# Four linear-attention transformer layers followed by a ternary-weight feed-forward block

A Trainium2 kernel in raw Bass, and a series of changes to it. Each change is traced through the code, then its result is given.

The kernel keeps 4096 tokens of width 128 in SBUF and runs four layers over two batches as eight calls of `step`, six of them inside `Fori(0, LAYERS - 1)`. A step does the attention and up-projection of one batch and, when `left` is true, the down-projection and second norm of the batch of the step before. The tensor engine writes every product into one of four two-bank PSUM tiles: in a step the position of a key in `ORDER` modulo `RING` picks the tile, and `free` waits for the reader of the preceding entry of that slot, passing over entries that are `None` or, within the step, absent; a `v2` entry of the step before gets no wait. The scalar engine computes exponentials, Gelu and squares, the vector engine sums and norms, and GpSimd low parts and partial sums; counting semaphores order all of them. After the steps, `TURNS` drives the tail with the outer norms and the ternary block.

## The inputs

The reference program's inputs, by name, type and shape:

~~~text
L0_attn_x: float32 [2, 2048, 128]
L0_attn_Wq: float32 [4, 128, 128]
L0_attn_bq: float32 [4, 128]
L0_attn_Wk: float32 [4, 128, 128]
L0_attn_bk: float32 [4, 128]
L0_attn_Wv: float32 [4, 128, 128]
L0_attn_bv: float32 [4, 128]
L0_attn_Wo: float32 [4, 128, 128]
L0_attn_bo: float32 [4, 128]
L0_attn_ln1_s: float32 [4, 128]
L0_attn_ln1_b: float32 [4, 128]
L0_attn_W1: float32 [4, 128, 512]
L0_attn_b1: float32 [4, 512]
L0_attn_W2: float32 [4, 512, 128]
L0_attn_b2: float32 [4, 128]
L0_attn_ln2_s: float32 [4, 128]
L0_attn_ln2_b: float32 [4, 128]
L0_ffn_W_fc: float32 [512, 128]
L0_ffn_ln_w: float32 [512]
L0_ffn_ln_b: float32 [512]
L0_ffn_W_proj: float32 [128, 512]
~~~

## The kernel

This version passes the check below. Parts that the changes do not touch are left out, as marked.

~~~python
from contextlib import ExitStack
import concourse.bass as bass
from concourse import mybir
P = 128
LAYERS = 4
BATCHES = 2
SEQ = 2048
TOKENS = BATCHES * SEQ
BANK = 512
PAIR = 2 * BANK
PAIRS = TOKENS // PAIR
PAIRS_PER_BATCH = PAIRS // BATCHES
FF = 512
FT = FF // P
ROW = 128
ROWS_PER_PAIR = PAIR // ROW
ROWS = PAIRS_PER_BATCH * ROWS_PER_PAIR
STEPS = LAYERS * BATCHES
LOW = 32
ZEPS = 1e-6
BLOCK_EPS = 1e-6
OUTER_EPS = 1e-5
F32 = mybir.dt.float32
F32R = mybir.dt.float32r
I32 = mybir.dt.int32
ALU = mybir.AluOpType
ACT = mybir.ActivationFunctionType
AX = mybir.AxisListType
WQ, WK, WV, WO, W1, W2 = 0, P, 2 * P, 3 * P, 4 * P, 4 * P + FF
PAR = W2 + FF
BQ, BK, BV, BO, LN1S, LN1B = range(6)
B2, LN2S, LN2B = range(3)
NATT, NOUT = 6, 3
LAYER_COLS = PAR + NATT + NOUT + FT
QKV = 3 * P
RSQRT_STEPS = 9
FOLD_STEPS = 7
RING = 4
ORDER = [("k", 0), ("v", 0), ("q", 0), ("k", 1), ("v", 1), ("q", 1), ("f", 0), ("fold", 0), ("o", 0), ("o", 1),
         ("f", 1), ("c1", 0), ("c2", 0), ("c1", 1), None, ("v1", 0), ("v1", 1), ("r1", 0),
         None, ("r1", 1), ("h", 0, 0), None, ("h", 0, 1), None, ("h", 0, 2), ("h", 0, 3), ("c2", 1), ("r2", 0),
         ("h", 1, 0), ("v2", 1), ("h", 1, 1), ("h", 1, 2), ("h", 1, 3), None, None, ("r2", 1)]
assert len(ORDER) % RING == 0
OF_STEP_BEFORE = ("f", "c2", "v2", "r2")
HIDDEN = [[("h", p, j) for j in range(FT)] for p in range(PAIRS)]
TURNS = [("f2", 2), ("f2+", 2), ("cx", 0), ("cx", 1), ("f2", 3), ("f2+", 3), ("vx", 0), ("c2", 2), ("c2", 3),
         ("rx", 0), ("rx", 1), ("v2", 1)] + HIDDEN[0] + HIDDEN[1]
TURNS += [("r2", 2), ("r2", 3), ("f", 0), ("f+", 0), ("cx", 2), ("cx", 3), ("g", 0), ("vx", 1), ("g", 1), ("f", 1),
          ("rx", 2), ("rx", 3), ("f+", 1), ("rf", 0)] + HIDDEN[2]
TURNS += [("rf", 1)] + HIDDEN[3] + [("cz", 0), ("g", 2), ("f", 2), ("f+", 2), ("rf", 2), ("g", 3), ("f", 3), ("f+", 3)]
TURNS += [("rf", 3), ("cz", 1), ("vz", 0), ("cz", 2), ("cz", 3), ("rz", 0), ("rz", 1), ("vz", 1), ("rz", 2), ("rz", 3)]
LAST = [key for key in TURNS if key[0][-1] != "+"]
def build(nc, x_in, layers_in, fc_in, proj_in, ffn_ln_in, out):
    with ExitStack() as ctx:
        def sb(name, shape, dt=F32):
            return ctx.enter_context(nc.sbuf_tensor(name, shape, dt))
        def sem(name):
            return ctx.enter_context(nc.semaphore(name))
        x = sb("x", [P, TOKENS])
        xh = sb("xh", [P, TOKENS], F32R)
        xl = sb("xl", [P, TOKENS], F32R)
        y = sb("y", [P, TOKENS])
        s = y
        yc = sb("yc", [P, TOKENS])
        h = sb("h", [P, 2, FT * PAIR])
        sq1 = sb("sq1", [P, 2, PAIR])
        sq2 = sb("sq2", [P, 2, PAIR])
        a1 = sb("a1", [P, 2, PAIR])
        a2 = sb("a2", [P, 2, PAIR])
        kw = sb("kw", [P, 2, PAIR])
        qw = sb("qw", [P, 2, PAIR])
        kk = sb("kk", [P, 2, PAIR])
        raw = sb("raw", [P, LAYER_COLS])
        wh = sb("wh", [P, QKV + FF], F32R)
# ... lines 75 to 85 left out
        fold = sb("fold", [P, FOLD_STEPS])
        bias_o = sb("bias_o", [P, 1])
        vv = sb("vv", [ROWS, ROW])
        tf = sb("tf", [ROWS, ROW])
# ... lines 90 to 108 left out
        tile = [ctx.enter_context(nc.psum_tensor(f"tile{n}", [P, PAIR], F32)) for n in range(RING)]
# ... lines 110 to 112 left out
        const_ready, zero_ready, g_part = (sem(n) for n in ("const_ready", "zero_ready", "g_part"))
        k_mm, v_mm, q_mm, fold_mm, o_mm, h_mm, f_mm, gam_mm, cb_mm, pw_mm, rf_mm, g_mm = (
            sem(n) for n in ("k_mm", "v_mm", "q_mm", "fold_mm", "o_mm", "h_mm", "f_mm", "gam_mm", "cb_mm", "pw_mm",
                             "rf_mm", "g_mm"))
        k_neg, k_exp, q_exp, s_ln, s_ready, o_once, o_ready, f_ready, h_ready, g_sq, p_out = (
            sem(n) for n in ("k_neg", "k_exp", "q_exp", "s_ln", "s_ready", "o_once", "o_ready", "f_ready", "h_ready",
                             "g_sq", "p_out"))
        att_ready, w_hi, w_lo, w1_hi, w1_lo, w2_ready, b_ready = (
            sem(n) for n in ("att_ready", "w_hi", "w_lo", "w1_hi", "w1_lo", "w2_ready", "b_ready"))
        k_round, k_ready, kv_ready, q_neg, q_round, q_max, folded, bias_ready = (
            sem(n) for n in ("k_round", "k_ready", "kv_ready", "q_neg", "q_round", "q_max", "folded", "bias_ready"))
        tern_step, gam_step, s_sum, moment, y_step = (
            sem(n) for n in ("tern_step", "gam_step", "s_sum", "moment", "y_step"))
# ... lines 126 to 131 left out
        def cols(n, p):
            return slice(n * SEQ + p * PAIR, n * SEQ + (p + 1) * PAIR)
        def bank_cols(n, p, at, width):
            return slice(n * SEQ + p * PAIR + at, n * SEQ + p * PAIR + at + width)
        def ge(eng, sem, value):
            if not isinstance(value, int) or value > 0:
                eng.wait_ge(sem, value)
        def slot_of(key):
            return ORDER.index(key) % RING
        def last_slot_of(key):
            return LAST.index(key) % RING
# ... lines 143 to 167 left out
        def _(sp):
            def load_x(p):
                sp.dma_start(x[:, p * PAIR:(p + 1) * PAIR], x_in[:, p * PAIR:(p + 1) * PAIR]).then_inc(x_loaded[p], 16)
            sp.dma_start(raw[:, 0:W1], layers_in[0][:, 0:W1]).then_inc(att_in, 16)
            sp.dma_start(raw[:, PAR:], layers_in[0][:, PAR:]).then_inc(att_in, 16)
# ... lines 173 to 186 left out
            for p in range(PAIRS):
                sp.wait_ge(x_norm["z"], p + 1)
                sp.dma_start(out[:, p * PAIR:(p + 1) * PAIR], x[:, p * PAIR:(p + 1) * PAIR]).then_inc(stored, 16)
            sp.wait_ge(stored, 16 * PAIRS)
        @block.gpsimd
        def _(pool):
# ... lines 193 to 219 left out
            def low_sums(n, done):
                for p in range(PAIRS_PER_BATCH):
                    c = cols(n, p)
                    pool.wait_ge(y_hi["2"], done + p + 1)
                    pool.tensor_tensor(xl[:, c], y[:, c], xh[:, c].bitcast(F32), ALU.subtract).then_inc(y_lo["2"], 1)
            def low_parts(n, t):
                low_sums(n, 2 * (t - 1))
                for p in range(PAIRS_PER_BATCH):
                    pool.wait_ge(x_new["2"], 2 * (t - 1) + p + 1)
                    pool.tensor_tensor(xl[:, cols(n, p)], x[:, cols(n, p)], xh[:, cols(n, p)].bitcast(F32),
                                       ALU.subtract).then_inc(x_lo["2"], 1)
# ... lines 231 to 235 left out
            for p in range(PAIRS):
                pool.wait_ge(h_ready, 2 * FT * STEPS + p * FT + 2)
                if p >= 2:
                    pool.wait_ge(g_mm, 2 * (p - 1))
                pool.tensor_tensor(kw[:, p % 2, :], h[:, p % 2, 0:PAIR], h[:, p % 2, PAIR:2 * PAIR],
                                   ALU.add).then_inc(g_part, 1)
                for j in range(2, FT):
                    pool.wait_ge(h_ready, 2 * FT * STEPS + p * FT + j + 1)
                    pool.wait_ge(g_part, p * (FT - 1) + j - 1)
                    pool.tensor_tensor(kw[:, p % 2, :], kw[:, p % 2, :], h[:, p % 2, j * PAIR:(j + 1) * PAIR],
                                       ALU.add).then_inc(g_part, 1)
        @block.scalar
        def _(act):
            def squares(k, slot, n, p, done, reuse=None):
                act.wait_ge(c_mm[k], done + 1)
                if reuse is not None:
                    act.wait_ge(var_mm[k], reuse)
                act.activation(squares_of[k][:, p, :], tile[slot][:, :], ACT.Square).then_inc(sq_ready[k], 1)
                act.activation(yc[:, cols(n, p)], tile[slot][:, :], ACT.Copy).then_inc(yc_ready[k], 1)
            def step(t, n, layer, attend=True, left=True):
                def exps(p):
                    m = 2 * t + p
                    act.wait_ge(k_mm, m + 1)
                    act.activation(kw[:, p, :], tile[slot_of(("k", p))][:, :], ACT.Relu, bias=minus_b[:, 1:2],
                                   scale=-1.0).then_inc(k_neg, 1)
                    act.wait_ge(k_neg, m + 1)
                    act.activation(kw[:, p, :], kw[:, p, :], ACT.Exp, scale=-1.0).then_inc(k_exp, 1)
                    act.wait_ge(q_mm, m + 1)
                    act.activation(qw[:, p, :], tile[slot_of(("q", p))][:, :], ACT.Relu, bias=minus_b[:, 0:1],
                                   scale=-1.0).then_inc(q_neg, 1)
                    act.wait_ge(q_neg, m + 1)
                    act.activation(qw[:, p, :], qw[:, p, :], ACT.Exp, scale=-1.0).then_inc(q_exp, 1)
                def shares(p):
                    act.wait_ge(folded, t * FOLD_STEPS + 3)
                    act.wait_ge(q_max, 2 * t + p + 1)
                    act.activation(s[:, cols(n, p)], s[:, cols(n, p)], ACT.Ln, bias=1.0,
                                   scale=fold[:, 2:3]).then_inc(s_ln, 1)
                def shares_out(p):
                    act.wait_ge(s_ln, 2 * t + p + 1)
                    act.activation(s[:, cols(n, p)], s[:, cols(n, p)], ACT.Exp, scale=-1.0).then_inc(s_ready, 1)
                if attend:
                    act.preload_act_table_set("natural_log_exp_and_others")
                    act.wait_ge(b_ready, 2 * (layer + 1))
                    exps(0)
                    exps(1)
                    shares(0)
                    shares_out(0)
                    shares(1)
                    shares_out(1)
                def fed(p):
                    act.wait_ge(f_mm, 2 * (t - 1) + p + 1)
                    act.activation(a2[:, p, :], tile[slot_of(("f", p))][:, :], ACT.Gelu_apprx_tanh,
                                   bias=outp[:, B2:B2 + 1]).then_inc(f_ready, 1)
                def up(p, js):
                    for j in js:
                        act.wait_ge(h_mm, 2 * FT * t + p * FT + j + 1)
                        act.activation(h[:, p, j * PAIR:(j + 1) * PAIR], tile[slot_of(("h", p, j))][:, :],
                                       ACT.Gelu_apprx_tanh, bias=b1[:, j:j + 1]).then_inc(h_ready, 1)
                if left:
                    fed(0)
                if attend:
                    act.wait_ge(bias_ready, t + 1)
                    for p in range(2):
                        act.wait_ge(o_mm, 2 * t + p + 1)
                        act.activation(a1[:, p, :], tile[slot_of(("o", p))][:, :], ACT.Gelu_apprx_tanh,
                                       bias=bias_o[:, 0:1]).then_inc(o_once, 1)
                        act.wait_ge(o_once, 2 * t + p + 1)
                        act.activation(a1[:, p, :], a1[:, p, :], ACT.Gelu_apprx_tanh).then_inc(o_ready, 1)
                squares("1", slot_of(("c1", 0)), n, 0, 2 * t)
                if left:
                    squares("2", slot_of(("c2", 0)), 1 - n, 0, 2 * (t - 1))
                squares("1", slot_of(("c1", 1)), n, 1, 2 * t + 1)
                def first_high(p, at, width, turn):
                    c = bank_cols(n, p, at, width)
                    act.wait_ge(x_norm["1"], 3 * t + turn + 1)
                    act.activation(xh[:, c], yc[:, c], ACT.Identity, bias=att[:, LN1B:LN1B + 1]).then_inc(x_hi["1"], 1)
                if left:
                    fed(1)
                if attend:
                    first_high(0, 0, BANK, 0)
                    first_high(0, BANK, BANK, 1)
                    first_high(1, 0, PAIR, 2)
                    up(0, range(FT))
                if left:
                    squares("2", slot_of(("c2", 1)), 1 - n, 1, 2 * (t - 1) + 1)
                if attend:
                    up(1, range(FT))
            step(0, 0, 0, left=False)
            with act.Fori(0, LAYERS - 1) as i:
                step(2 * i + 1, 1, i)
                step(2 * i + 2, 0, i + 1)
            step(STEPS - 1, 1, LAYERS - 1)
            def last_fed(p):
                m = 2 * STEPS - PAIRS + p
                act.wait_ge(f_mm, m + 1)
                act.activation(a2[:, p % 2, :], tile[last_slot_of(("f2", p))][:, :], ACT.Gelu_apprx_tanh,
                               bias=outp[:, B2:B2 + 1]).then_inc(f_ready, 1)
            def last_squares(k, p):
                first = 2 * STEPS - PAIRS if k == "2" else 0
                squares(k, last_slot_of((f"c{k}", p)), p // 2, p % 2, first + p, 1 if k != "2" and p >= 2 else None)
            def last_hidden(p):
                q = p % 2
                for j in range(FT):
                    act.wait_ge(h_mm, 2 * FT * STEPS + p * FT + j + 1)
                    if p >= 2 and j == 0:
                        act.wait_ge(f_mm, 2 * STEPS + p - 1)
                        act.wait_ge(g_part, (p - 1) * (FT - 1))
                    act.activation(h[:, q, j * PAIR:(j + 1) * PAIR], tile[last_slot_of(("h", p, j))][:, :],
                                   ACT.Gelu).then_inc(h_ready, 1)
            def hidden_squares(p):
                q = p % 2
                if p >= 2:
                    act.wait_ge(s_sum, (p - 1) * (FT - 1))
                    act.wait_ge(g_mm, 2 * (p - 1))
                for j, square in enumerate((a1, qw, kk, a2)):
                    act.wait_ge(h_ready, 2 * FT * STEPS + p * FT + j + 1)
                    act.activation(square[:, q, :], h[:, q, j * PAIR:(j + 1) * PAIR], ACT.Square).then_inc(g_sq, 1)
            def projected(p):
                act.wait_ge(f_mm, 2 * STEPS + p + 1)
                act.activation(yc[:, cols(p // 2, p % 2)], tile[last_slot_of(("f", p))][:, :], ACT.Copy).then_inc(p_out, 1)
# ... lines 356 to 380 left out
        def _(dve):
# ... lines 382 to 409 left out
            def normed(k, c, rstd, pairs, done, scale, shift=None, parts=None):
                dve.wait_ge(r_mm[k], pairs)
                dve.wait_ge(yc_ready[k], pairs)
                dve.scalar_tensor_tensor(x[:, c], yc[:, c], scale, rstd, ALU.mult, ALU.mult).then_inc(x_norm[k], 1)
                dve.wait_ge(x_norm[k], done + 1)
                if parts is not None:
                    dve.tensor_scalar(xh[:, c], x[:, c], 0.0 if shift is None else shift, None, ALU.add).then_inc(x_hi[k], 1)
                    dve.wait_ge(x_hi[k], parts + 1)
                if shift is not None:
                    dve.tensor_scalar(x[:, c], x[:, c], shift, None, ALU.add).then_inc(x_new[k], 1)
            def split_sum(n, p, done):
                dve.wait_ge(y_ready["2"], done + 1)
                dve.tensor_copy(xh[:, cols(n, p)], y[:, cols(n, p)]).then_inc(y_hi["2"], 1)
            def split_low(k, c):
                dve.tensor_tensor(xl[:, c], x[:, c], xh[:, c].bitcast(F32), ALU.subtract).then_inc(x_lo[k], 1)
            def take_attention(layer):
                if isinstance(layer, int):
                    dve.wait_ge(att_in, 32)
                else:
                    dve.wait_ge(w_in, 16 * (layer + 1))
                dve.tensor_copy(wh[:, 0:QKV], raw[:, 0:QKV]).then_inc(w_hi, 1)
                dve.tensor_copy(att[:, :], raw[:, PAR:PAR + NATT]).then_inc(att_ready, 1)
                dve.tensor_copy(wo[:, :], raw[:, WO:WO + P]).then_inc(att_ready, 1)
                dve.wait_ge(w_hi, layer + 1)
                dve.tensor_tensor(wl[:, 0:QKV], raw[:, 0:QKV], wh[:, 0:QKV].bitcast(F32), ALU.subtract).then_inc(w_lo, 1)
                dve.wait_ge(att_ready, 2 * layer + 2)
                dve.tensor_scalar(minus_b[:, :], att[:, BQ:BK + 1], -1.0, None, ALU.mult).then_inc(b_ready, 1)
                dve.tensor_scalar(b_plus[:, :], att[:, BQ:BK + 1], 1.0, None, ALU.add).then_inc(b_ready, 1)
                dve.wait_ge(b_ready, 2 * (layer + 1))
            def take_up(layer):
                dve.wait_ge(w_in, 16 * (layer + 1))
                dve.tensor_copy(wh[:, QKV:], raw[:, W1:W1 + FF]).then_inc(w1_hi, 1)
                dve.wait_ge(w1_hi, layer + 1)
                dve.tensor_tensor(wl[:, QKV:], raw[:, W1:W1 + FF], wh[:, QKV:].bitcast(F32), ALU.subtract).then_inc(w1_lo, 1)
                dve.tensor_copy(b1[:, :], raw[:, PAR + NATT + NOUT:LAYER_COLS]).then_inc(w1_lo, 1)
            def take_down(layer):
                dve.tensor_copy(w2[:, :], raw[:, W2:W2 + FF]).then_inc(w2_ready, 1)
                dve.tensor_copy(outp[:, :], raw[:, PAR + NATT:PAR + NATT + NOUT]).then_inc(w2_ready, 1)
                dve.wait_ge(w2_ready, 2 * (layer + 1))
            def weight_means():
                dve.wait_ge(ffn_in, 48)
                for n, w in enumerate((fc, proj)):
                    dve.tensor_reduce(gam[:, n, 0:1], w, AX.X, ALU.add, apply_absolute_value=True).then_inc(gam_step, 1)
# ... lines 453 to 467 left out
            def scaled_projection():
                dve.wait_ge(cb_mm, 1)
                dve.tensor_copy(cb[:, :], tile[slot_of(("f", 1))][:, 0:1]).then_inc(gam_step, 1)
                for j in range(FT):
                    dve.tensor_scalar(pw[:, j * P:(j + 1) * P], pw[:, j * P:(j + 1) * P], ffn_norm[:, j:j + 1], None,
                                      ALU.mult).then_inc(gam_step, 1)
                dve.wait_ge(gam_step, 3 + FT)
            def centered_projection():
                dve.wait_ge(pw_mm, 1)
                for j in range(FT):
                    dve.tensor_tensor(pw[:, j * P:(j + 1) * P], pw[:, j * P:(j + 1) * P], tile[slot_of(("v2", 1))][:, 0:P],
                                      ALU.subtract).then_inc(gam_step, 1)
            def step(t, n, layer, attend=True, left=True, next_layer=None, last=False):
                def keys(p):
                    m = 2 * t + p
                    k_tile, v_tile = (tile[slot_of((z, p))] for z in "kv")
                    dve.wait_ge(k_exp, m + 1)
                    dve.tensor_scalar(kw[:, p, :], kw[:, p, :], -1.0, 1.0, ALU.add, ALU.add).then_inc(k_round, 1)
# ... lines 486 to 492 left out
                def queries(p):
                    m = 2 * t + p
                    q_tile = tile[slot_of(("q", p))]
                    dve.wait_ge(q_exp, m + 1)
                    dve.tensor_scalar(qw[:, p, :], qw[:, p, :], -1.0, 1.0, ALU.add, ALU.add).then_inc(q_round, 1)
                    dve.wait_ge(q_round, m + 1)
                    dve.scalar_tensor_tensor(s[:, cols(n, p)], q_tile[:, :], b_plus[:, 0:1], qw[:, p, :], ALU.add,
                                             ALU.max).then_inc(q_max, 1)
# ... lines 501 to 515 left out
                def constant_part():
                    dve.wait_ge(fold_mm, t + 1)
                    dve.tensor_tensor(bias_o[:, :], tile[slot_of(("fold", 0))][:, 0:1], att[:, BO:BO + 1],
                                      ALU.add).then_inc(bias_ready, 1)
                b = 1 - n
                if attend:
                    keys(0)
                    queries(0)
# ... lines 524 to 527 left out
                    if n == 0:
                        take_up(layer)
                def second_sum(p):
                    dve.wait_ge(f_ready, 2 * (t - 1) + p + 1)
                    dve.tensor_tensor(y[:, cols(b, p)], a2[:, p, :], x[:, cols(b, p)], ALU.add).then_inc(y_ready["2"], 1)
                    split_sum(b, p, 2 * (t - 1) + p)
                def second_rsqrt():
                    dve.wait_ge(var_mm["2"], t)
                    rsqrt_of("2", t - 1, tile[slot_of(("v2", 1))][0:ROWS_PER_PAIR, 0:ROW], ROWS_PER_PAIR,
                             rr2[0:ROWS_PER_PAIR, 1, :], rr2[LOW:LOW + ROWS_PER_PAIR, 1, :], BLOCK_EPS)
                def second_norm(p):
                    m = 2 * (t - 1) + p
                    normed("2", cols(b, p), tile[slot_of(("r2", p))][:, :], m + 1, m, outp[:, LN2S:LN2S + 1],
                           outp[:, LN2B:LN2B + 1], None if last else PAIRS + m)
                def first_scaled(p, at, width):
                    c = bank_cols(n, p, at, width)
                    dve.wait_ge(r_mm["1"], 2 * t + p + 1)
                    dve.wait_ge(yc_ready["1"], 2 * t + p + 1)
                    dve.scalar_tensor_tensor(yc[:, c], yc[:, c], att[:, LN1S:LN1S + 1], tile[slot_of(("r1", p))][:, at:at + width],
                                             ALU.mult, ALU.mult).then_inc(x_norm["1"], 1)
                def first_shifted(p, at, width, turn):
                    c = bank_cols(n, p, at, width)
                    dve.wait_ge(x_norm["1"], 3 * t + turn + 1)
                    dve.tensor_scalar(x[:, c], yc[:, c], att[:, LN1B:LN1B + 1], None, ALU.add).then_inc(x_new["1"], 1)
                def first_low(p, at, width, turn):
                    dve.wait_ge(x_new["1"], 3 * t + turn + 1)
                    dve.wait_ge(x_hi["1"], 3 * t + turn + 1)
                    split_low("1", bank_cols(n, p, at, width))
                if not left:
                    weight_means()
                if left:
                    second_sum(0)
                if attend:
                    for p in range(2):
                        dve.wait_ge(o_ready, 2 * t + p + 1)
                        dve.tensor_tensor(y[:, cols(n, p)], a1[:, p, :], x[:, cols(n, p)], ALU.add).then_inc(y_ready["1"], 1)
                if not left:
                    ternary()
                    scaled_projection()
                if attend:
                    for p, rows, rr in ((0, ROWS_PER_PAIR, rr2[:, 0, :]), (1, ROWS, rr1)):
                        dve.wait_ge(var_mm["1"], 2 * t + p + 1)
                        rsqrt_of("1", 2 * t + p, tile[slot_of(("v1", p))][0:rows, 0:ROW], rows, rr[0:rows, :],
                                 rr[LOW:LOW + rows, :], BLOCK_EPS)
                    first_scaled(0, 0, BANK)
                    first_shifted(0, 0, BANK, 0)
                    first_scaled(0, BANK, BANK)
                    first_low(0, 0, BANK, 0)
                    first_shifted(0, BANK, BANK, 1)
                    first_low(0, BANK, BANK, 1)
                    first_scaled(1, 0, PAIR)
                if left:
                    second_sum(1)
                if attend:
                    first_shifted(1, 0, PAIR, 2)
                    first_low(1, 0, PAIR, 2)
                if left:
                    second_norm(0)
                    if attend and n == 1 and next_layer is not None:
                        take_attention(next_layer)
                    second_rsqrt()
                    second_norm(1)
                else:
                    centered_projection()
                if attend and n == 0:
                    if left:
                        dve.wait_ge(x_new["2"], 2 * t)
                    take_down(layer)
            take_attention(0)
            for p in range(PAIRS_PER_BATCH):
                dve.wait_ge(x_loaded[p], 16)
                dve.tensor_copy(xh[:, cols(0, p)], x[:, cols(0, p)]).then_inc(x_hi["2"], 1)
                dve.wait_ge(x_hi["2"], p + 1)
                split_low("2", cols(0, p))
            step(0, 0, 0, left=False)
            with dve.Fori(0, LAYERS - 1) as i:
                step(2 * i + 1, 1, i, next_layer=i + 1)
                step(2 * i + 2, 0, i + 1)
            step(STEPS - 1, 1, LAYERS - 1, last=True)
            def last_sum(p):
                c = cols(p // 2, p % 2)
                dve.wait_ge(f_ready, 2 * STEPS - PAIRS + p + 1)
                dve.tensor_tensor(y[:, c], a2[:, p % 2, :], x[:, c], ALU.add).then_inc(y_ready["2"], 1)
                split_sum(p // 2, p % 2, 2 * STEPS - PAIRS + p)
            def outer_sum(p):
                c = cols(p // 2, p % 2)
                if p % 2 == 0:
                    dve.wait_ge(x_again[p // 2], 16)
                dve.wait_ge(x_new["2"], 2 * STEPS - PAIRS + p + 1)
                dve.tensor_tensor(y[:, c], y[:, c], x[:, c], ALU.add).then_inc(y_ready["x"], 1)
            def rsqrt_rows(k, b, call, eps):
                dve.wait_ge(var_mm[k], call + 1)
                rr = (rr1, rr3)[b]
                rsqrt_of(k, call, tile[last_slot_of((f"v{k}", b))][0:ROWS, 0:ROW], ROWS, rr[0:ROWS, :],
                         rr[LOW:LOW + ROWS, :], eps)
            def last_second(p):
                m = 2 * STEPS - PAIRS + p
                normed("2", cols(p // 2, p % 2), tile[last_slot_of(("r2", p))][:, :], m + 1, m, outp[:, LN2S:LN2S + 1],
                       outp[:, LN2B:LN2B + 1])
            def outer(p):
                c = cols(p // 2, p % 2)
                normed("x", c, tile[last_slot_of(("rx", p))][:, :], p + 1, p, 1.0, parts=p)
                split_low("x", c)
            def last_norm(p):
                normed("z", cols(p // 2, p % 2), tile[last_slot_of(("rz", p))][:, :], p + 1, p, 1.0)
            def square_sum(p):
                for j, square in enumerate((qw, kk, a2)):
                    m = p * (FT - 1) + j
                    dve.wait_ge(g_sq, p * FT + j + 2)
                    if j > 0:
                        dve.wait_ge(s_sum, m)
                    dve.tensor_tensor(a1[:, p % 2, :], a1[:, p % 2, :], square[:, p % 2, :], ALU.add).then_inc(s_sum, 1)
            def hidden_rsqrt(p):
                dve.wait_ge(g_mm, 2 * (p + 1))
                g = tile[last_slot_of(("g", p))][0:ROWS_PER_PAIR, :]
                m, v = mu[0:ROWS_PER_PAIR, :], vv[0:ROWS_PER_PAIR, :]
                def variance(done):
                    dve.tensor_copy(m, g[:, 0:ROW]).then_inc(moment, 1)
                    dve.tensor_scalar(v, g[:, BANK:BANK + ROW], OUTER_EPS, None, ALU.add).then_inc(moment, 1)
                    dve.wait_ge(moment, 3 * p + 2)
                    dve.tensor_tensor(m, m, m, ALU.mult).then_inc(moment, 1)
                    dve.wait_ge(moment, 3 * p + 3)
                    dve.tensor_tensor(v, v, m, ALU.subtract).then_inc(done, 1)
                rsqrt_of("g", p, None, ROWS_PER_PAIR, rr2[0:ROWS_PER_PAIR, p % 2, :],
                         rr2[LOW:LOW + ROWS_PER_PAIR, p % 2, :], OUTER_EPS, variance)
            def fed_forward(p):
                c = cols(p // 2, p % 2)
                dve.wait_ge(rf_mm, p + 1)
                dve.wait_ge(p_out, p + 1)
                dve.tensor_tensor(yc[:, c], yc[:, c], tile[last_slot_of(("rf", p))][:, :], ALU.mult).then_inc(y_step, 1)
                dve.wait_ge(y_step, p + 1)
                dve.scalar_tensor_tensor(y[:, c], yc[:, c], cb[:, 0:1], x[:, c], ALU.add, ALU.add).then_inc(y_ready["z"], 1)
# ... lines 660 to 693 left out
        def _(pe):
            def halves(slot):
                return [(tile[slot][:, c * BANK:(c + 1) * BANK], c * BANK) for c in range(PAIR // BANK)]
            def part(n, p, at):
                return slice(n * SEQ + p * PAIR + at, n * SEQ + p * PAIR + at + BANK)
# ... lines 699 to 710 left out
            def mean_rows(dst, weights, rows, src, row0, first, last):
                for r in range(ROWS_PER_PAIR):
                    at = ROWS - 1 - row0 - r
                    mm = pe.matmul(dst, weights[:, at:at + rows], src[:, r * ROW:(r + 1) * ROW],
                                   start=first and r == 0, stop=last and r == ROWS_PER_PAIR - 1)
                return mm
            def spread(slot, rr, rows, row0):
                for r in range(ROWS_PER_PAIR):
                    mm = pe.matmul(tile[slot][:, r * ROW:(r + 1) * ROW], pick[0:LOW + rows, row0 + r, :], rr,
                                   start=True, stop=True)
                return mm
            def weight_sums(slot):
                pe.wait_ge(const_ready, 9)
                pe.wait_ge(gam_step, 2)
                for n in range(2):
                    mm = pe.matmul(tile[slot][:, n:n + 1], ones[:, :], gam[:, n, 0:1], start=True, stop=True)
                mm.then_inc(gam_mm, 1)
            def projected_ln_b(slot):
                pe.wait_ge(tern_step, 10)
                for j in range(FT):
                    mm = pe.matmul(tile[slot][:, 0:1], pw[:, j * P:(j + 1) * P], ffn_norm[:, FT + j:FT + j + 1],
                                   start=(j == 0), stop=(j == FT - 1))
                mm.then_inc(cb_mm, 1)
            def projection_means(slot):
                pe.wait_ge(gam_step, 3 + FT)
                for j in range(FT):
                    mm = pe.matmul(tile[slot][:, 0:P], ones_ff[:, :], pw[:, j * P:(j + 1) * P], start=(j == 0),
                                   stop=(j == FT - 1))
                mm.then_inc(pw_mm, 1)
            def step(t, n, layer, attend=True, left=True):
                def absent(key):
                    return key is None or not (left if key[0] in OF_STEP_BEFORE else attend)
                def free(key):
                    at = ORDER.index(key) - RING
                    while absent(ORDER[at]) if at >= 0 else ORDER[at] is None:
                        at -= RING
                    earlier = ORDER[at]
                    if at < 0 and earlier[0] == "r2":
                        pe.wait_ge(x_hi["2"], 2 * t + earlier[1] + 1)
                    elif at < 0 and earlier[0] == "v2":
                        pass
                    elif at < 0:
                        ge(pe, *reader(t - 1, earlier))
                    else:
                        ge(pe, *reader(t, earlier))
                    return slot_of(key)
# ... lines 757 to 771 left out
                def qkv(p):
                    for name, w0, done in (("k", WK, k_mm), ("v", WV, v_mm), ("q", WQ, q_mm)):
                        product([free((name, p))], [w0], p, done, lambda half: (x_hi["2"], 2 * t + p + 1),
                                lambda half: (x_lo["2"], 2 * t + p + 1))
                def up(p, js):
                    pe.wait_ge(w1_lo, 2 * layer + 2)
                    product([free(("h", p, j)) for j in js], [QKV + j * P for j in js], p, h_mm,
                            lambda half: (x_hi["1"], 3 * t + (half + 1 if p == 0 else 3)),
                            lambda half: (x_lo["1"], 3 * t + (half + 1 if p == 0 else 3)))
                def down(p, half):
                    if half == 0:
                        free(("f", p))
                        pe.wait_ge(h_ready, 2 * FT * (t - 1) + (p + 1) * FT)
                    dst, at = halves(slot_of(("f", p)))[half]
                    for j in range(FT):
                        mm = pe.matmul(dst, w2[:, j * P:(j + 1) * P], h[:, p, j * PAIR + at:j * PAIR + at + BANK],
                                       start=(j == 0), stop=(j == FT - 1))
                    if half == 1:
                        mm.then_inc(f_mm, 1)
                def attention_out():
                    slot = free(("fold", 0))
                    pe.wait_ge(folded, (t + 1) * FOLD_STEPS)
                    pe.matmul(tile[slot][:, 0:1], wo[:, :], fold[:, 5:6], start=True, stop=True).then_inc(fold_mm, 1)
                    for p in range(2):
                        slot = free(("o", p))
                        pe.wait_ge(s_ready, 2 * t + p + 1)
                        for dst, at in halves(slot):
                            mm = pe.matmul(dst, wo_kv[:, :], s[:, part(n, p, at)], start=True, stop=True)
                        mm.then_inc(o_mm, 1)
                def first_variance(p):
                    slot = free(("v1", p))
                    joint = p == 1 and left
                    rows = ROWS if p == 1 else ROWS_PER_PAIR
                    dst = tile[slot][0:rows, 0:ROW]
                    if joint:
                        pe.wait_ge(sq_ready["2"], 2 * (t - 1) + 1)
                        mean_rows(dst, slide, rows, sq2[:, 0, :], ROWS_PER_PAIR, True, False)
                    pe.wait_ge(sq_ready["1"], 2 * t + p + 1)
                    mean_rows(dst, slide, rows, sq1[:, p, :], 0, not joint, True).then_inc(var_mm["1"], 1)
                def second_variance():
                    slot = free(("v2", 1))
                    pe.wait_ge(sq_ready["2"], 2 * (t - 1) + 2)
                    mean_rows(tile[slot][0:ROWS_PER_PAIR, 0:ROW], slide, ROWS_PER_PAIR, sq2[:, 1, :], 0,
                              True, True).then_inc(var_mm["2"], 1)
                def first_rstd(p):
                    slot = free(("r1", p))
                    pe.wait_ge(r_ready["1"], 2 * (2 * t + p + 1))
                    if p == 0:
                        mm = spread(slot, rr2[:, 0, :], ROWS_PER_PAIR, 0)
                    else:
                        mm = spread(slot, rr1[:, :], ROWS, 0)
                    mm.then_inc(r_mm["1"], 1)
                def second_rstd(p):
                    slot = free(("r2", p))
                    if p == 0:
                        pe.wait_ge(r_ready["1"], 4 * (t + 1))
                        mm = spread(slot, rr1[:, :], ROWS, ROWS_PER_PAIR)
                    else:
                        pe.wait_ge(r_ready["2"], 2 * t)
                        mm = spread(slot, rr2[:, 1, :], ROWS_PER_PAIR, 0)
                    mm.then_inc(r_mm["2"], 1)
                def first_centered(p):
                    centered("1", free(("c1", p)), n, p, 2 * t + p + 1)
                def second_centered(p):
                    centered("2", free(("c2", p)), 1 - n, p, 2 * (t - 1) + p + 1)
                if attend:
                    pe.wait_ge(w_lo, layer + 1)
                    qkv(0)
                    qkv(1)
                if left:
                    pe.wait_ge(w2_ready, 2 * (layer if attend and n == 0 else layer + 1) if attend else 2 * LAYERS)
                    down(0, 0)
                    down(0, 1)
                if attend:
                    attention_out()
                if left:
                    down(1, 0)
                else:
                    weight_sums(free(("c2", 0)))
                first_centered(0)
                if left:
                    second_centered(0)
                first_centered(1)
                if not left:
                    projected_ln_b(free(("f", 1)))
                first_variance(0)
                first_variance(1)
                first_rstd(0)
                if left:
                    down(1, 1)
                if attend:
                    first_rstd(1)
                    up(0, [0, 1])
                    up(0, [2])
                    up(0, [3])
                if left:
                    second_centered(1)
                    second_rstd(0)
                if attend:
                    up(1, [0])
                if left:
                    second_variance()
                else:
                    projection_means(free(("v2", 1)))
                if attend:
                    up(1, [1])
                    up(1, [2])
                    up(1, [3])
                if left:
                    second_rstd(1)
            step(0, 0, 0, left=False)
            pe.wait_ge(gam_step, 3 + 2 * FT)
            with pe.Fori(0, LAYERS - 1) as i:
                step(2 * i + 1, 1, i)
                step(2 * i + 2, 0, i + 1)
            step(STEPS - 1, 1, LAYERS - 1)
            def last(key):
                kind, p = key[0], key[1]
                n, q = p // 2, p % 2
                if kind in ("f", "f+", "f2", "f2+"):
                    half = int(kind[-1] == "+")
                    name, weights, ready = ("f2", w2, 2 * FT * (STEPS - 1) + (q + 1) * FT) if kind[:2] == "f2" else (
                        "f", pw, 2 * FT * STEPS + (p + 1) * FT)
                    slot = last_slot_of((name, p))
                    if half == 0:
                        freed(slot, (name, p))
                        pe.wait_ge(h_ready, ready)
                    dst, at = halves(slot)[half]
                    for j in range(FT):
                        mm = pe.matmul(dst, weights[:, j * P:(j + 1) * P], h[:, q, j * PAIR + at:j * PAIR + at + BANK],
                                       start=(j == 0), stop=(j == FT - 1))
                    if half == 1:
                        mm.then_inc(f_mm, 1)
                    return
                slot = last_slot_of(key)
                freed(slot, key)
                if kind == "h":
                    j = key[2]
# ... lines 910 to 916 left out
                elif kind == "g":
                    pe.wait_ge(g_part, (p + 1) * (FT - 1))
                    pe.wait_ge(s_sum, (p + 1) * (FT - 1))
                    for bank, src in enumerate((kw, a1)):
                        mean_rows(tile[slot][0:ROWS_PER_PAIR, bank * BANK:bank * BANK + ROW], slide_ff, ROWS_PER_PAIR,
                                  src[:, q, :], 0, True, True).then_inc(g_mm, 1)
                elif kind == "rf":
# ... lines 924 to 939 left out
            def freed(slot, key):
                at = LAST.index(key) - RING
                if at >= 0:
                    pe.wait_ge(*last_reader(LAST[at]))
                    return
                while ORDER[at] is None:
                    at -= RING
                pe.wait_ge(*reader(STEPS - 1, ORDER[at]))
            for key in TURNS:
                last(key)
def kernel(**inputs):
# ... lines 951 to 969 left out
    args = [nc.dram_tensor(n, v.shape, mybir.dt.from_np(v.dtype), kind="ExternalInput").ap() for n, v in arrays.items()]
    out = nc.dram_tensor("out_t", (P, TOKENS), F32, kind="ExternalOutput").ap()
# ... lines 972 to 975 left out
~~~

## The check

Each version is built for the chip and then run in the instruction-level simulator with its race detector on. The run must end, and the outputs must be finite and agree with the reference within bounds. A version can fail by a data race (a PSUM bank conflict among them), a semaphore race, a deadlock, NaN or inf, wrong values, a read of memory that it has not written, or a refusal by the build. The simulator fills memory that was never written with NaN and refuses most reads of bytes that still belong to an earlier tile.

## Change 1, to the kernel above

~~~diff
--- before.py
+++ after.py
@@ -38,8 +38,8 @@
 RING = 4
 ORDER = [("k", 0), ("v", 0), ("q", 0), ("k", 1), ("v", 1), ("q", 1), ("f", 0), ("fold", 0), ("o", 0), ("o", 1),
          ("f", 1), ("c1", 0), ("c2", 0), ("c1", 1), None, ("v1", 0), ("v1", 1), ("r1", 0),
-         None, ("r1", 1), ("h", 0, 0), None, ("h", 0, 1), None, ("h", 0, 2), ("h", 0, 3), ("c2", 1), ("r2", 0),
-         ("h", 1, 0), ("v2", 1), ("h", 1, 1), ("h", 1, 2), ("h", 1, 3), None, None, ("r2", 1)]
+         None, ("h", 0, 0), ("h", 0, 1), None, ("r1", 1), ("h", 0, 2), ("h", 0, 3), ("c2", 1), ("r2", 0),
+         ("h", 1, 0), ("v2", 1), ("h", 1, 1), ("h", 1, 2), None, None, ("h", 1, 3), None, ("r2", 1)]
 assert len(ORDER) % RING == 0
 OF_STEP_BEFORE = ("f", "c2", "v2", "r2")
 HIDDEN = [[("h", p, j) for j in range(FT)] for p in range(PAIRS)]
~~~

The change reorders `ORDER`, so that `("r1", 1)`, `("c2", 1)`, `("r2", 0)`, `("v2", 1)` and all of the `h` products take other slots of the ring. Two things are to be checked: whether `first_rstd(1)` overwrites the slot of `("f", 1)` only after its last reader is done, and whether `("v2", 1)` has been read before the next step's `("k", 0)`, for which `free` issues no wait.

`("r1", 1)` stands at index 22, slot 2. With `left` true, `free` walks over 18 and 14, both `None`, to `("f", 1)` at 10 and issues `ge(pe, *reader(t, earlier))`. That reader, `fed(1)`, needs `f_mm` from `down(1, 1)`, issued ahead of `first_rstd(1)`, so the wait exists and is met. In step 0 the slot holds the column of `projected_ln_b`. `scaled_projection` copies it to `cb` and waits for `gam_step` 3 + 4 = 7, copy included, before the `rsqrt_of` calls whose `r_ready["1"]` of 4 `first_rstd(1)` awaits.

`("v2", 1)` stands at 28, slot 0, and 32 is `None`, so the next `("k", 0)` walks from -4 to -8 and takes `pass`. In a `left` step the tensor engine ends with `second_rstd(1)`, which awaits `r_ready["2"]` at `2 * t`; the `rr2` rows it spreads were computed from that tile by `second_rsqrt`. After step 0, `pe.wait_ge(gam_step, 3 + 2 * FT)` demands 11, which includes the four subtractions of `centered_projection`. Each tile is read before it is rewritten.

Verdict: it passes the check.

Result: the version passed the check.

## Change 2, on top of change 1

~~~diff
--- before.py
+++ after.py
@@ -39,7 +39,7 @@
 ORDER = [("k", 0), ("v", 0), ("q", 0), ("k", 1), ("v", 1), ("q", 1), ("f", 0), ("fold", 0), ("o", 0), ("o", 1),
          ("f", 1), ("c1", 0), ("c2", 0), ("c1", 1), None, ("v1", 0), ("v1", 1), ("r1", 0),
          None, ("h", 0, 0), ("h", 0, 1), None, ("r1", 1), ("h", 0, 2), ("h", 0, 3), ("c2", 1), ("r2", 0),
-         ("h", 1, 0), ("v2", 1), ("h", 1, 1), ("h", 1, 2), None, None, ("h", 1, 3), None, ("r2", 1)]
+         ("h", 1, 0), ("v2", 1), ("h", 1, 1), ("h", 1, 2), None, ("h", 1, 3), None, None, ("r2", 1)]
 assert len(ORDER) % RING == 0
 OF_STEP_BEFORE = ("f", "c2", "v2", "r2")
 HIDDEN = [[("h", p, j) for j in range(FT)] for p in range(PAIRS)]
@@ -309,13 +309,15 @@
                     c = bank_cols(n, p, at, width)
                     act.wait_ge(x_norm["1"], 3 * t + turn + 1)
                     act.activation(xh[:, c], yc[:, c], ACT.Identity, bias=att[:, LN1B:LN1B + 1]).then_inc(x_hi["1"], 1)
+                if attend:
+                    first_high(0, 0, BANK, 0)
                 if left:
                     fed(1)
                 if attend:
-                    first_high(0, 0, BANK, 0)
                     first_high(0, BANK, BANK, 1)
+                    up(0, [0, 1])
                     first_high(1, 0, PAIR, 2)
-                    up(0, range(FT))
+                    up(0, [2, 3])
                 if left:
                     squares("2", slot_of(("c2", 1)), 1 - n, 1, 2 * (t - 1) + 1)
                 if attend:
@@ -579,6 +581,7 @@
                 if left:
                     second_sum(1)
                 if attend:
+                    first_scaled(1, 0, PAIR)
                     first_shifted(1, 0, PAIR, 2)
                     first_low(1, 0, PAIR, 2)
                 if left:
@@ -860,8 +863,8 @@
                 if left:
                     down(1, 1)
                 if attend:
+                    up(0, [0, 1])
                     first_rstd(1)
-                    up(0, [0, 1])
                     up(0, [2])
                     up(0, [3])
                 if left:
~~~

The change moves `("h", 1, 3)` one place earlier in `ORDER`, starts `up(0, [0, 1])` sooner on two engines, and adds a `first_scaled(1, 0, PAIR)` call after `second_sum(1)`. Two things are to be checked: whether `yc` is scaled once per step with `x_norm["1"]` rising by three, and whether `("h", 1, 3)` is written only after its slot's previous contents are read, also with `left=False`.

`first_scaled(1, 0, PAIR)` is now called after `first_low(0, BANK, BANK, 1)` and again after `second_sum(1)`. Each call multiplies `yc` in place, so pair 1 is scaled twice, and `x_norm["1"]` rises by four per step against waits of `3 * t + turn + 1`.

In step 0 `second_sum(1)` is not issued, and the second call directly follows the first on the vector engine. Its waits are `r_mm["1"]` at 2 and `yc_ready["1"]` at 2, which the first call has already passed. Between the two calls nothing waits for the third `x_norm["1"]`, which marks the first call's write of `yc` as complete. The Trainium skill, page "VectorE: DVE Perf Modes", states that the drain between two vector instructions does not make a read after a write safe without a semaphore. The second call's read of `yc` races with the first call's write.

`("h", 1, 3)` is at 32, slot 0, behind `("v2", 1)` at 28. With `left=False`, `absent` skips that entry to `("h", 0, 3)`, although `centered_projection` still reads the tile. This second fault comes later: `centered_projection` stands behind both `first_scaled` calls.

Verdict: it fails with a data race.

Result: the version failed with a data race.

~~~text
RaceCondition: Single-core race (core 0)
READ(yc) without proper synchronization with prior op WRITE(yc) which is DVE instruction #79, but this READ is only synchronized with DVE instructions through #78.
Prior Instruction I-874 : DVE TensorScalarPtr wait:S[yc_ready_1]>=2 out=[dt.float32@yc_set+1024:[[4096, 128], [1, 1024]]] in=[dt.float32@yc_set+1024:[[4096, 128], [1, 1024]], dt.float32@att_set+4:[[6, 128], [1, 1]], dt.float32@tile2_set:[[1024, 128], [1, 1024]]] op0=AluOpType.mult reverse0=False op1=AluOpType.mult reverse1=False apply_transpose=False is_tensor_scalar_addr=False is_scalar_tensor_tensor=True is_tensor_tensor_scan=False negate_second_output=False  update:S[x_norm_1]++1
[cut]
~~~

## Change 3, on top of change 1

~~~diff
--- before.py
+++ after.py
@@ -39,7 +39,7 @@
 ORDER = [("k", 0), ("v", 0), ("q", 0), ("k", 1), ("v", 1), ("q", 1), ("f", 0), ("fold", 0), ("o", 0), ("o", 1),
          ("f", 1), ("c1", 0), ("c2", 0), ("c1", 1), None, ("v1", 0), ("v1", 1), ("r1", 0),
          None, ("h", 0, 0), ("h", 0, 1), None, ("r1", 1), ("h", 0, 2), ("h", 0, 3), ("c2", 1), ("r2", 0),
-         ("h", 1, 0), ("v2", 1), ("h", 1, 1), ("h", 1, 2), None, None, ("h", 1, 3), None, ("r2", 1)]
+         ("h", 1, 0), ("v2", 1), ("h", 1, 1), ("h", 1, 2), None, ("h", 1, 3), None, None, ("r2", 1)]
 assert len(ORDER) % RING == 0
 OF_STEP_BEFORE = ("f", "c2", "v2", "r2")
 HIDDEN = [[("h", p, j) for j in range(FT)] for p in range(PAIRS)]
@@ -309,13 +309,15 @@
                     c = bank_cols(n, p, at, width)
                     act.wait_ge(x_norm["1"], 3 * t + turn + 1)
                     act.activation(xh[:, c], yc[:, c], ACT.Identity, bias=att[:, LN1B:LN1B + 1]).then_inc(x_hi["1"], 1)
+                if attend:
+                    first_high(0, 0, BANK, 0)
                 if left:
                     fed(1)
                 if attend:
-                    first_high(0, 0, BANK, 0)
                     first_high(0, BANK, BANK, 1)
+                    up(0, [0, 1])
                     first_high(1, 0, PAIR, 2)
-                    up(0, range(FT))
+                    up(0, [2, 3])
                 if left:
                     squares("2", slot_of(("c2", 1)), 1 - n, 1, 2 * (t - 1) + 1)
                 if attend:
@@ -575,7 +577,6 @@
                     first_low(0, 0, BANK, 0)
                     first_shifted(0, BANK, BANK, 1)
                     first_low(0, BANK, BANK, 1)
-                    first_scaled(1, 0, PAIR)
                 if left:
                     second_sum(1)
                 if attend:
@@ -860,8 +861,8 @@
                 if left:
                     down(1, 1)
                 if attend:
+                    up(0, [0, 1])
                     first_rstd(1)
-                    up(0, [0, 1])
                     up(0, [2])
                     up(0, [3])
                 if left:
~~~

The change moves `("h", 1, 3)` in `ORDER`, starts `up(0, [0, 1])` earlier on two engines, and removes the `first_scaled(1, 0, PAIR)` call before `second_sum(1)`. Two things are to be checked: whether `("h", 1, 3)` waits for the last read of its slot in every step, and whether `x_norm["1"]` reaches the count that `first_high(1, 0, PAIR, 2)` and `first_shifted(1, 0, PAIR, 2)` await.

`("h", 1, 3)` is at index 32, slot 0, and `("v2", 1)` at 28 is the entry before it. With `left` true, `free` stops there and waits for its reader. In step 0 `absent` is true for that entry, and the walk ends at `("h", 0, 3)`, index 24. Yet `projection_means(free(("v2", 1)))` has written this tile for `centered_projection`. In step 0 the wait for the last read is missing.

`x_norm["1"]` rises once per `first_scaled` call. Two calls are left, `(0, 0, BANK)` and `(0, BANK, BANK)`, so the count in step 0 ends at 2. `first_shifted(1, 0, PAIR, 2)` waits for 3 * 0 + 2 + 1 = 3. The next `first_scaled` is that of step 1, on the same vector queue behind this wait, so the vector engine waits for itself and stops.

The scalar engine parks at `first_high(1, 0, PAIR, 2)` on the same count, with `h_ready` at 2 after `up(0, [0, 1])`. The tensor engine's `up(1, [0])` then waits in `free` for the third read, that of `("h", 0, 2)`. It stands ahead of `projection_means`, so the slot fault is never reached.

Verdict: it deadlocks.

Result: the version deadlocked.

~~~text
DeadlockException: Deadlock detected!
simulate(): machine quiescent with 14 timeline(s) still parked — deadlock:
  Core 0: DVE waits for an instruction of its own.
  The program has branches, so an instruction said to be still to come may never run.
  Core 0: DVE is stuck at I-873 (TensorScalarPtr, kernel.py:553): x_norm_1 (Sem192) is 2 and must be >= 3. DVE I-1054 (TensorScalarPtr, kernel.py:548) would add 1, but comes 86 instructions after this wait, on the same engine; 5 more instructions would add to it.
  Core 0: PL 
~~~

## Change 4, on top of change 1

~~~diff
--- before.py
+++ after.py
@@ -309,13 +309,15 @@
                     c = bank_cols(n, p, at, width)
                     act.wait_ge(x_norm["1"], 3 * t + turn + 1)
                     act.activation(xh[:, c], yc[:, c], ACT.Identity, bias=att[:, LN1B:LN1B + 1]).then_inc(x_hi["1"], 1)
+                if attend:
+                    first_high(0, 0, BANK, 0)
                 if left:
                     fed(1)
                 if attend:
-                    first_high(0, 0, BANK, 0)
                     first_high(0, BANK, BANK, 1)
+                    up(0, [0, 1])
                     first_high(1, 0, PAIR, 2)
-                    up(0, range(FT))
+                    up(0, [2, 3])
                 if left:
                     squares("2", slot_of(("c2", 1)), 1 - n, 1, 2 * (t - 1) + 1)
                 if attend:
@@ -575,10 +577,10 @@
                     first_low(0, 0, BANK, 0)
                     first_shifted(0, BANK, BANK, 1)
                     first_low(0, BANK, BANK, 1)
+                if left:
+                    second_sum(1)
+                if attend:
                     first_scaled(1, 0, PAIR)
-                if left:
-                    second_sum(1)
-                if attend:
                     first_shifted(1, 0, PAIR, 2)
                     first_low(1, 0, PAIR, 2)
                 if left:
@@ -860,23 +862,21 @@
                 if left:
                     down(1, 1)
                 if attend:
+                    up(0, [0, 1])
                     first_rstd(1)
-                    up(0, [0, 1])
                     up(0, [2])
                     up(0, [3])
                 if left:
                     second_centered(1)
                     second_rstd(0)
-                if attend:
-                    up(1, [0])
+                up(1, [0])
                 if left:
                     second_variance()
                 else:
                     projection_means(free(("v2", 1)))
-                if attend:
-                    up(1, [1])
-                    up(1, [2])
-                    up(1, [3])
+                up(1, [1])
+                up(1, [2])
+                up(1, [3])
                 if left:
                     second_rstd(1)
             step(0, 0, 0, left=False)
~~~

The change starts `up(0, [0, 1])` earlier on two engines, moves `first_scaled(1, 0, PAIR)` behind `second_sum(1)`, and drops the `attend` guards around `up(1, ...)`. Two things are to be checked: whether the new orders of `fed(1)`, `second_sum(1)`, `first_scaled(1, 0, PAIR)` and `first_rstd(1)` leave no cycle of waits, and whether every tensor-engine call of `step` has `attend` true.

With `left` true, `first_rstd(0)` lets the vector engine scale both banks of pair 0. The scalar engine runs `first_high(0, 0, BANK, 0)`, then `fed(1)` on the `f_mm` of `down(1, 1)`, which is issued right after `first_rstd(0)`, then the second bank. That gives `x_hi["1"]` and, through `first_low`, `x_lo["1"]` at 3t + 2, all that `up(0, [0, 1])` asks of them. `first_rstd(1)` follows: `free` finds `("f", 1)` read by `fed(1)`, and `rsqrt_of` has run. `second_sum(1)` takes `f_ready` from `fed(1)`, and `first_scaled(1, 0, PAIR)` behind it takes `r_mm["1"]` at 2t + 2. No wait points back. In step 0 `fed(1)`, `down(1, 1)` and `second_sum(1)` drop out, while `first_rstd(1)` stays under `if attend:`.

The tensor engine calls `step(0, 0, 0, left=False)`, two steps in `pe.Fori` and `step(STEPS - 1, 1, LAYERS - 1)`. None passes `attend`, so its default `True` holds. The unguarded `up(1, ...)` calls are issued once per step, and `h_mm` rises by the eight that the scalar engine counts.

Verdict: it passes the check.

Result: the version passed the check.

## Change 5, on top of change 1

~~~diff
--- before.py
+++ after.py
@@ -39,7 +39,7 @@
 ORDER = [("k", 0), ("v", 0), ("q", 0), ("k", 1), ("v", 1), ("q", 1), ("f", 0), ("fold", 0), ("o", 0), ("o", 1),
          ("f", 1), ("c1", 0), ("c2", 0), ("c1", 1), None, ("v1", 0), ("v1", 1), ("r1", 0),
          None, ("h", 0, 0), ("h", 0, 1), None, ("r1", 1), ("h", 0, 2), ("h", 0, 3), ("c2", 1), ("r2", 0),
-         ("h", 1, 0), ("v2", 1), ("h", 1, 1), ("h", 1, 2), None, None, ("h", 1, 3), None, ("r2", 1)]
+         ("h", 1, 0), ("v2", 1), ("h", 1, 1), ("h", 1, 2), None, ("h", 1, 3), None, None, ("r2", 1)]
 assert len(ORDER) % RING == 0
 OF_STEP_BEFORE = ("f", "c2", "v2", "r2")
 HIDDEN = [[("h", p, j) for j in range(FT)] for p in range(PAIRS)]
@@ -309,13 +309,15 @@
                     c = bank_cols(n, p, at, width)
                     act.wait_ge(x_norm["1"], 3 * t + turn + 1)
                     act.activation(xh[:, c], yc[:, c], ACT.Identity, bias=att[:, LN1B:LN1B + 1]).then_inc(x_hi["1"], 1)
+                if attend:
+                    first_high(0, 0, BANK, 0)
                 if left:
                     fed(1)
                 if attend:
-                    first_high(0, 0, BANK, 0)
                     first_high(0, BANK, BANK, 1)
+                    up(0, [0, 1])
                     first_high(1, 0, PAIR, 2)
-                    up(0, range(FT))
+                    up(0, [2, 3])
                 if left:
                     squares("2", slot_of(("c2", 1)), 1 - n, 1, 2 * (t - 1) + 1)
                 if attend:
@@ -860,8 +862,8 @@
                 if left:
                     down(1, 1)
                 if attend:
+                    up(0, [0, 1])
                     first_rstd(1)
-                    up(0, [0, 1])
                     up(0, [2])
                     up(0, [3])
                 if left:
~~~

The change moves `("h", 1, 3)` one place earlier in `ORDER` and starts `up(0, [0, 1])` before `first_rstd(1)` on the tensor engine and before `first_high(1, 0, PAIR, 2)` on the scalar engine. Two things are to be checked: whether `up(0, [0, 1])` needs nothing that follows `first_rstd(1)`, and whether the slot of `("v2", 1)` is read before `("h", 1, 3)` overwrites it in every step.

`up(0, [0, 1])` takes the slots of `("v1", 0)` and `("v1", 1)`, indices 15 and 16, which `rsqrt_of` reads. It awaits `x_hi["1"]` and `x_lo["1"]` at 3t + 1 and 3t + 2, from pair 0, scaled with `("r1", 0)`. `first_low(0, BANK, BANK, 1)` stands ahead of `first_scaled(1, 0, PAIR)`, and the one wait in `fed(1)` is for `down(1, 1)`, issued earlier. Nothing here needs `first_rstd(1)`.

`("h", 1, 3)` is at 32 and `("v2", 1)` at 28, slot 0 for both. In step 0 `projection_means` writes that tile, and `centered_projection` reads its columns `0:P` four times after `dve.wait_ge(pw_mm, 1)`. With `left=False`, `absent` skips `("v2", 1)`, so `free` waits only for the scalar engine's read of `("h", 0, 3)` at 24.

The other waits of `up(1, [3])`, `w1_lo` at 2 and `x_hi["1"]` and `x_lo["1"]` at 3, come from work ahead of `centered_projection`, and the `gam_step` wait stands after the step. The product's write to the first bank of the tile is unordered with the vector engine's reads. The Trainium skill, page "PSUM — Partial Sum Buffer", calls two engines on one bank and quadrant at the same time a hardware error.

Verdict: it fails with a data race.

Result: the version failed with a data race.

~~~text
PsumBankConflict: PSUM bank conflict (core 0): DVE READ(tile0) and the earlier PE WRITE(tile0) both use PSUM bank 0, partitions 0-31, and nothing orders them: the earlier instruction is PE instruction #132 and engine DVE is only synchronized with PE instructions through #117. Two engines may not access one 2048-byte PSUM bank within the same 32-partition quadrant at the same time, reads included and whether or not their bytes overlap (here partitions 0-127 on PE and 0-127 on DVE): the bank is one single-ported RAM per partition and the hardware does not arbitrate. On trn2 the NEFF runs to completion and NRT reports TRAINIUM_NC_ERROR_TYPE_PSUM_COLLISION (NRT_EXEC_COMPLETED_WITH_ERR, code 1004), a colliding read can return corrupted data and a colliding Activation or DVE write is mostly dropped; measured for every pairing of a PE write, an Activation read or write and a DVE read or write in one block, clean across quadrants and across banks. Order the two with a semaphore wait, or put them on different banks. (neuron-cc's scheduler fences such pairs, in a pass concourse does not run; Tile serializes the accesses to each PSUM bank.)
[cut]
~~~
